# A change to a kernel

A Trainium2 kernel in Tile. Each change is traced through the code before it is run; then its result is given, and at the end why.

## The inputs

From the reference program:

~~~python
kernel_name = 'mk_seq_preln_d1_jaxref_r4_f6ece6'
~~~

The reference program's inputs, by name, type and shape:

~~~text
L0_attn_x: float32 [2, 2048, 256]
L0_attn_W1q: float32 [256, 256]
L0_attn_b1q: float32 [256]
L0_attn_W2q: float32 [256, 256]
L0_attn_b2q: float32 [256]
L0_attn_W1k: float32 [256, 256]
L0_attn_b1k: float32 [256]
L0_attn_W2k: float32 [256, 256]
L0_attn_b2k: float32 [256]
L0_attn_W1v: float32 [256, 256]
L0_attn_b1v: float32 [256]
L0_attn_W2v: float32 [256, 256]
L0_attn_b2v: float32 [256]
L0_attn_ln_w: float32 [256]
L0_attn_ln_b: float32 [256]
L0_ffn_tile_sigs: float32 [8, 32]
L0_ffn_W: float32 [8, 256, 256]
L0_ffn_b: float32 [8, 256]
~~~

## The kernel

This version passes the check below. Lines that stand in the diff are not repeated here, as marked.

~~~python
from contextlib import ExitStack
import numpy as np
import concourse.bass as bass
import concourse.tile as tile
from concourse import mybir
from concourse.bass import ds
from concourse._compat import with_exitstack
F32 = mybir.dt.float32
FR = mybir.dt.float32r
I32 = mybir.dt.int32
AF = mybir.ActivationFunctionType
ALU = mybir.AluOpType
AX = mybir.AxisListType
PSUM = bass.MemoryType.PSUM
DRAM = bass.MemoryType.DRAM
P = 128
B, T, D = 2, 2048, 256
NT = T // P
NE = 8
# ... lines 20 to 36 stand in the diff
    pool = ctx.enter_context(tc.tile_pool(name="pool", bufs=1))
    ps = ctx.enter_context(tc.tile_pool(name="ps", bufs=5, space=PSUM))
    pso = ctx.enter_context(tc.tile_pool(name="pso", bufs=2, space=PSUM))
    pss = ctx.enter_context(tc.tile_pool(name="pss", bufs=1, space=PSUM))
    dram = ctx.enter_context(tc.tile_pool(name="dram", bufs=1, space=DRAM))
    ncnt = [0]
    def t_(shape, dt, tag, bufs=1, pl=None):
        ncnt[0] += 1
        return (pl or pool).tile(shape, dt, tag=tag, name=f"{tag}_{ncnt[0]}", bufs=bufs)
    def mm_ps():
        return t_([P, 512], F32, "mm", 5, ps)
    def split(hi_eng, lo_eng, src, hi, lo):
        if hi_eng is nc.scalar:
            nc.scalar.copy(hi, src)
# ... lines 51 to 89 stand in the diff
    def stats(src, mv):
# ... lines 91 to 321 stand in the diff
        nc.vector.tensor_scalar(s2, sg, 0.0, None, op0=ALU.is_lt)
        nc.vector.tensor_tensor(s1, s1, s2, op=ALU.subtract)
        pm = mm_ps()
        for t in range(NT):
            nc.tensor.matmul(pm[:, t * NE : (t + 1) * NE], pe_t[t // GT][:, (t % GT) * P : (t % GT + 1) * P], s1, start=True, stop=True)
        W_ = NT * NE
        sc = t_([P, NT, NE], F32, "sc")
        nc.vector.tensor_copy(sc, pm[:, :W_].rearrange("p (t e) -> p t e", e=NE))
        mx = t_([P, NT], F32, "mx")
        nc.vector.tensor_reduce(mx, sc, axis=AX.X, op=ALU.max)
        eq = t_([P, NT, NE], F32, "eq")
        nc.vector.tensor_tensor(eq, sc, mx.unsqueeze(2).to_broadcast([P, NT, NE]), op=ALU.is_ge)
        ie = cs[:, C_IE : C_IE + NE]
        nc.vector.tensor_tensor(eq, eq, ie.unsqueeze(1).to_broadcast([P, NT, NE]), op=ALU.mult)
        mi = t_([P, NT], F32, "mi")
        nc.vector.tensor_reduce(mi, eq, axis=AX.X, op=ALU.min)
        oh = t_([P, NT, NE], F32, "oh")
        nc.vector.tensor_tensor(
            oh, mi.unsqueeze(2).to_broadcast([P, NT, NE]), ie.unsqueeze(1).to_broadcast([P, NT, NE]), op=ALU.is_equal
        )
        ix = t_([P, NT], F32, "ix")
# ... lines 343 to 366 stand in the diff
            pb = t_([P, n, NE], F32, "r_pb")
            rks = t_([P, n, NE], F32, "r_rks")
            ohs = t_([P, n, NE], F32, "r_ohs")
            i = 0
            while i < n:
                j = i
                while j + 1 < n and sgm[j + 1][1] == sgm[j][1] + 1:
                    j += 1
                a, w = sgm[i][1], j + 1 - i
                nc.vector.tensor_copy(pa[:, i : i + w, :], rk[:, 1, a : a + w, :])
                nc.vector.tensor_tensor(
                    rks[:, i : i + w, :], rk[:, 0, a : a + w, :], rk[:, 1, a : a + w, :], op=ALU.subtract
                )
                nc.vector.tensor_copy(ohs[:, i : i + w, :], oh[:, a : a + w, :])
                i = j + 1
            st = 1
            while st < n:
                nc.vector.tensor_copy(pb[:, :st, :], pa[:, :st, :])
                nc.vector.tensor_tensor(pb[:, st:, :], pa[:, st:, :], pa[:, : n - st, :], op=ALU.add)
                pa, pb = pb, pa
                st *= 2
            cnt = pa[:, n - 1, :]
            gt = t_([P, NE, n], F32, "r_gt")
            nc.vector.tensor_tensor(
                gt,
                cnt.unsqueeze(2).to_broadcast([P, NE, n]),
                cs[:, C_MT : C_MT + n].unsqueeze(1).to_broadcast([P, NE, n]),
                op=ALU.is_gt,
            )
            nbk = t_([P, NE], F32, "r_nbk")
            nc.vector.tensor_reduce(nbk, gt, axis=AX.X, op=ALU.add)
            ea = t_([P, NE], F32, "r_ea")
            eb = t_([P, NE], F32, "r_eb")
            nc.vector.tensor_copy(ea, nbk)
            for st in (1, 2, 4):
                nc.vector.tensor_copy(eb[:, :st], ea[:, :st])
                nc.vector.tensor_tensor(eb[:, st:], ea[:, st:], ea[:, : NE - st], op=ALU.add)
                ea, eb = eb, ea
            nc.vector.tensor_tensor(eb, ea, nbk, op=ALU.subtract)
            nc.vector.tensor_tensor(rks, rks, pa, op=ALU.add)
            nc.vector.scalar_tensor_tensor(
                rks, eb.unsqueeze(1).to_broadcast([P, n, NE]), float(P), rks, op0=ALU.mult, op1=ALU.add
            )
            nc.vector.tensor_tensor(rks, rks, ohs, op=ALU.mult)
            sf = t_([P, n], F32, "r_sf")
# ... lines 412 to 418 stand in the diff
                ea[0:1, :].unsqueeze(1).to_broadcast([1, nb, NE]),
                cs[0:1, C_BI : C_BI + nb].unsqueeze(2).to_broadcast([1, nb, NE]),
                op=ALU.is_le,
            )
            be = t_([1, nb], F32, "r_be")
            nc.vector.tensor_reduce(be, le, axis=AX.X, op=ALU.add)
# ... lines 425 to 476 stand in the diff
                oob_is_err=False,
# ... lines 478 to 519 stand in the diff
    "0x1.47ae140000000p-7", "0x1.7089340000000p-8", "0x1.9e7c660000000p-9", "0x1.d22a500000000p-10",
    "0x1.0624dc0000000p-10", "0x1.26d4280000000p-11", "0x1.4b96c00000000p-12", "0x1.74eea60000000p-13",
]
def _consts():
    c = np.zeros((P, C_W), np.float32)
    c[:, C_ID : C_ID + P] = np.eye(P)
    i = np.arange(P)
    c[:, C_MASK : C_MASK + P] = i[:, None] <= i[None, :]
    c[:, C_TRI : C_TRI + P] = i[:, None] < i[None, :]
# ... lines 529 to 534 stand in the diff
    ang = np.arange(T, dtype=np.float32)[:, None] * div
    pe = np.zeros((T, NPOS), np.float32)
    pe[:, 0::2] = np.sin(ang)
    pe[:, 1::2] = np.cos(ang)
    return c, rowid, np.ascontiguousarray(pe.T)
def kernel(**inputs):
    import concourse.bacc as _bacc
    from concourse.bass_utils import run_bass_kernel_spmd as _run
    a = {k: np.asarray(v) for k, v in inputs.items()}
    L = lambda n: a["L0_attn_" + n]
    cst, rowid, peT = _consts()
    arrays = {
        "x": L("x").reshape(B * T, D),
        "wmlp": np.stack([L("W1q"), L("W1k"), L("W1v"), L("W2q"), L("W2k"), L("W2v")]),
        "bcol": np.stack([L(n).reshape(2, P) for n in ("b1q", "b1k", "b1v", "b2q", "b2k")]).reshape(10, P).T,
        "brow": np.stack([L("b2v"), L("ln_w"), L("ln_b")]),
        "sigT": a["L0_ffn_tile_sigs"].T,
        "peT": peT,
        "wffn": a["L0_ffn_W"].transpose(0, 2, 1),
        "bffn": a["L0_ffn_b"],
        "cst": cst,
        "rowid": rowid,
    }
    arrays = {k: np.ascontiguousarray(v) for k, v in arrays.items()}
    nc = _bacc.Bacc("TRN2", target_bir_lowering=False, num_devices=1)
    args = [
        nc.dram_tensor(k, v.shape, mybir.dt.from_np(v.dtype), kind="ExternalInput").ap() for k, v in arrays.items()
    ]
    args.append(nc.dram_tensor("out", (B * T, D), F32, kind="ExternalOutput").ap())
    with tile.TileContext(nc) as tc:
        tile_kernel(tc, *args)
    r = _run(nc, [arrays], core_ids=[0])
    return r.results[0]["out"].reshape(B, T, D)
~~~

## The check

Each version is built for the chip and then run in the instruction-level simulator with its race detector on. The run must end, and the outputs must be finite and agree with the reference within bounds. A version can fail by a data race, a semaphore race, a deadlock, NaN or inf, wrong values, a read of memory that it has not written, or a refusal by the build. The simulator fills memory that was never written with NaN and refuses most reads of bytes that still belong to an earlier tile. Tile gives a tile its slot at its first write; tiles of one tag take their slots in the order in which the code first writes them, while other ready work may be reordered; a deadlock over slots is found when the kernel is built.

## Change 1, to the kernel above

~~~diff
--- before.py
+++ after.py
@@ -20,17 +20,20 @@
 NPOS = 32
 GT = 4
 GW = GT * P
+NG = B * T // GW
+GB = NG // B
+FAHEAD, FSTART = 4, 6
 EPS = 1e-5
 SCALE = 1.0 / float(np.sqrt(np.float32(256 * 512)))
 RW = 516
 OOB = 1 << 20
 SEGMENTS = [
-    [(0, t) for t in range(NT)],
-    [(1, t) for t in range(NT)],
+    [(0, t) for t in range(NT)] + [(1, t) for t in range(NT // 2)],
+    [(1, t) for t in range(NT // 2, NT)],
 ]
 NBLK = [len(s) + NE - 1 for s in SEGMENTS]
-C_ID, C_MASK, C_TRI, C_ONE, C_IE, C_MT, C_BI = 0, 128, 256, 384, 512, 520, 552
-C_W = C_BI + 40
+C_ID, C_MASK, C_TRI, C_ONE, C_IE, C_MT, C_BI, C_PI = 0, 128, 256, 384, 512, 520, 552, 592
+C_W = C_PI + NE - 1
 @with_exitstack
 def tile_kernel(ctx: ExitStack, tc: tile.TileContext, x, wmlp, bcol, brow, sigT, peT, wffn, bffn, cst, rowid, out):
     nc = tc.nc
@@ -51,39 +54,38 @@
         else:
             hi_eng.tensor_copy(hi, src)
         lo_eng.tensor_tensor(lo, src, hi, op=ALU.subtract)
-    x_tiles = {}
-    xflat = x
-    def load_x(g, per_chunk=False):
-        xt = t_([P, GT, D], F32, "x", 2)
-        src = xflat[g * GW : (g + 1) * GW, :].rearrange("(c p) d -> p c d", p=P)
-        if per_chunk:
-            for c in range(GT):
-                nc.sync.dma_start(xt[:, c, :], src[:, c, :])
-        else:
-            nc.sync.dma_start(xt, src)
-        x_tiles[g] = xt
-    load_x(0, True)
+    half = t_([P, 1], F32, "half")
+    nc.gpsimd.memset(half, -0.5)
+    warm = t_([P, 1], F32, "warm")
+    nc.scalar.activation(warm, half, AF.Gelu)
     cs = t_([P, C_W], F32, "cs")
-    nc.scalar.dma_start(cs, cst)
     ident = cs[:, C_ID : C_ID + P]
     maskT = cs[:, C_MASK : C_MASK + P]
     bc = t_([P, 10], F32, "bc")
-    nc.scalar.dma_start(bc, bcol)
-    half = t_([P, 1], F32, "half")
-    nc.gpsimd.memset(half, -0.5)
-    wh, wl = {}, {}
-    def load_w(m, eng_dma):
-        st = t_([P, 2, D], F32, "y", 3)
-        eng_dma.dma_start(st, wmlp[m].rearrange("(k p) n -> p k n", p=P))
-        h = t_([P, 2, D], FR, f"wh{m}")
-        l = t_([P, 2, D], FR, f"wl{m}")
-        split(nc.scalar, nc.vector, st, h, l)
-        wh[m], wl[m] = h, l
     rows_bc = t_([P, 3, D], F32, "rbc")
     bvc, lnw, lnb = rows_bc[:, 0, :], rows_bc[:, 1, :], rows_bc[:, 2, :]
+    now = [0]
+    due = {}
+    def later(n, f, *a):
+        due.setdefault(now[0] + n, []).append((f, a))
+    def slot(f, *a):
+        for g_, b_ in due.pop(now[0], []):
+            g_(*b_)
+        f(*a)
+        now[0] += 1
+    def idle():
+        pass
+    wst, wh, wl = {}, {}, {}
+    def load_w(m, eng):
+        wst[m] = t_([P, 2, D], F32, "y", 3)
+        eng.dma_start(wst[m], wmlp[m].rearrange("(k p) n -> p k n", p=P))
+    def split_w(m):
+        wh[m] = t_([P, 2, D], FR, f"wh{m}")
+        wl[m] = t_([P, 2, D], FR, f"wl{m}")
+        split(nc.scalar, nc.vector, wst[m], wh[m], wl[m])
     def rstd_of(mv, n):
-        r = t_([P, n], F32, f"rstd{n}", 3)
-        v = t_([P, n], F32, f"veps{n}", 3)
+        r = t_([P, n], F32, f"rstd{n}", 4)
+        v = t_([P, n], F32, f"veps{n}", 4)
         nc.vector.tensor_scalar_add(v, mv[:, :, 1], EPS)
         nc.gpsimd.tensor_tensor(r, v, half.to_broadcast([P, n]), op=ALU.pow)
         return r
@@ -91,231 +93,241 @@
         st = t_([P, 6], F32, "bst", 3)
         nc.vector.bn_stats(st, src)
         nc.vector.bn_aggr(mv, st)
-    xTs, xbs = {}, {}
-    def ln1(g, fine=False):
-        xt = x_tiles[g]
-        pT = [mm_ps() for _ in range(2)]
-        mv = t_([P, GT, 2], F32, "mv1", 2)
-        if fine:
-            rs = []
-            for c in range(GT):
-                stats(xt[:, c, :], mv[:, c, :])
-                rs.append(rstd_of(mv[:, c : c + 1, :], 1)[:, 0:1])
-        else:
-            for c in range(GT):
-                stats(xt[:, c, :], mv[:, c, :])
-            r4 = rstd_of(mv, GT)
-            rs = [r4[:, c : c + 1] for c in range(GT)]
-        for c in range(GT):
-            xn = t_([P, D], F32, "xn", 2)
-            nc.vector.tensor_scalar(xn, xt[:, c, :], mv[:, c, 0:1], rs[c], op0=ALU.subtract, op1=ALU.mult)
-            for k in range(2):
-                nc.tensor.transpose(pT[k][:, c * P : (c + 1) * P], xn[:, k * P : (k + 1) * P], ident)
-        xh, xl = [], []
-        for k in range(2):
-            h = t_([P, GW], FR, "xh", 3)
-            l = t_([P, GW], FR, "xl", 3)
-            split(nc.scalar, nc.vector, pT[k], h, l)
-            xh.append(h)
-            xl.append(l)
-        xTs[g] = (xh, xl)
-    def xb_of(g):
-        xt = x_tiles.pop(g)
-        xb = []
-        for c in range(GT):
-            b_ = t_([P, D], F32, "xb", 6)
-            nc.gpsimd.tensor_tensor(b_, xt[:, c, :], lnb, op=ALU.add)
-            xb.append(b_)
-        xbs[g] = xb
-    def mm6(po, lh, ll, rh, rl, first=True, last=True):
+    def mm6(po, lh, ll, rh, rl):
         seq = [(lh[0], rh[0]), (lh[1], rh[1]), (ll[0], rh[0]), (ll[1], rh[1]), (lh[0], rl[0]), (lh[1], rl[1])]
         for i, (a, b_) in enumerate(seq):
-            nc.tensor.matmul(po, a, b_, start=first and i == 0, stop=last and i == 5)
-    def layer1(g, m):
-        xh, xl = xTs[g]
-        hh, hl = [], []
-        for o in range(2):
-            pm = mm_ps()
-            osl = slice(o * P, (o + 1) * P)
-            mm6(pm, [wh[m][:, k, osl] for k in range(2)], [wl[m][:, k, osl] for k in range(2)], xh, xl)
-            h32 = t_([P, GW], F32, "f32", 4)
-            nc.scalar.activation(h32, pm, AF.Gelu, bias=bc[:, 2 * m + o : 2 * m + o + 1])
-            h = t_([P, GW], FR, "hh", 4)
-            l = t_([P, GW], FR, "hl", 4)
-            split(nc.vector, nc.gpsimd, h32, h, l)
-            hh.append(h)
-            hl.append(l)
-        return hh, hl
-    def layer2T(m, hh, hl, tag):
-        res = []
-        for o in range(2):
-            pm = mm_ps()
-            osl = slice(o * P, (o + 1) * P)
-            mm6(pm, [wh[m][:, k, osl] for k in range(2)], [wl[m][:, k, osl] for k in range(2)], hh, hl)
-            r = t_([P, GW], F32, tag, 2)
-            nc.scalar.activation(r, pm, AF.Identity, bias=bc[:, 2 * m + o : 2 * m + o + 1])
-            res.append(r)
-        return res
-    state = {}
-    def mlp(g):
-        hh, hl = layer1(g, 1)
-        k32 = layer2T(4, hh, hl, "k32")
-        hh, hl = layer1(g, 0)
-        q32 = layer2T(3, hh, hl, "q32")
-        qh, ql = [], []
+            nc.tensor.matmul(po, a, b_, start=i == 0, stop=i == 5)
+    G = [dict() for _ in range(NG)]
+    def load_x(g, per_chunk=False):
+        xt = t_([P, GT, D], F32, "x", 2)
+        src = x[g * GW : (g + 1) * GW, :].rearrange("(c p) d -> p c d", p=P)
+        if per_chunk:
+            for c in range(GT):
+                nc.sync.dma_start(xt[:, c, :], src[:, c, :])
+        else:
+            nc.sync.dma_start(xt, src)
+        G[g]["x"] = xt
+        G[g]["mv"] = t_([P, GT, 2], F32, "mv1", 2)
+        G[g]["r"] = [None] * GT
+        G[g]["xn"] = [None] * GT
+        G[g]["xb"] = [None] * GT
+    def ln1_stats(g, c, own=False):
+        d = G[g]
+        stats(d["x"][:, c, :], d["mv"][:, c, :])
+        if own:
+            d["r"][c] = rstd_of(d["mv"][:, c : c + 1, :], 1)[:, 0:1]
+    def ln1_rstd(g):
+        r4 = rstd_of(G[g]["mv"], GT)
+        G[g]["r"] = [r4[:, c : c + 1] for c in range(GT)]
+    def ln1_norm(g, c):
+        d = G[g]
+        d["xn"][c] = t_([P, D], F32, "xn", 4)
+        nc.vector.tensor_scalar(
+            d["xn"][c], d["x"][:, c, :], d["mv"][:, c, 0:1], d["r"][c], op0=ALU.subtract, op1=ALU.mult
+        )
+    def xb_of(g, c):
+        d = G[g]
+        d["xb"][c] = t_([P, D], F32, "xb", 6)
+        nc.gpsimd.tensor_tensor(d["xb"][c], d["x"][:, c, :], lnb, op=ALU.add)
+    def u_X(g, chunks=range(GT)):
+        d = G[g]
+        if "pT" not in d:
+            d["pT"] = [mm_ps() for _ in range(2)]
+        for c in chunks:
+            for k in range(2):
+                nc.tensor.transpose(d["pT"][k][:, c * P : (c + 1) * P], d["xn"][c][:, k * P : (k + 1) * P], ident)
+        if chunks[-1] == GT - 1:
+            d["xh"], d["xl"] = [], []
+            for k in range(2):
+                h = t_([P, GW], FR, "xh", 2)
+                l = t_([P, GW], FR, "xl", 2)
+                nc.scalar.copy(h, d["pT"][k])
+                d["xh"].append(h)
+                d["xl"].append(l)
+            later(1, X_lo, g)
+    def X_lo(g):
+        d = G[g]
         for k in range(2):
-            h = t_([P, GW], FR, "qh", 3)
-            l = t_([P, GW], FR, "ql", 3)
-            split(nc.vector, nc.vector, q32[k], h, l)
-            qh.append(h)
-            ql.append(l)
-        kth, ktl = [], []
-        for cp in range(2):
-            pm = mm_ps()
-            for j in range(2):
-                c = cp * 2 + j
-                for k in range(2):
-                    nc.tensor.transpose(pm[:, j * D + k * P : j * D + (k + 1) * P], k32[k][:, c * P : (c + 1) * P], ident)
-            h = t_([P, 2, D], FR, "kth", 3)
-            l = t_([P, 2, D], FR, "ktl", 3)
-            split(nc.scalar, nc.vector, pm.rearrange("p (j d) -> p j d", j=2), h, l)
-            for j in range(2):
-                kth.append(h[:, j, :])
-                ktl.append(l[:, j, :])
+            nc.vector.tensor_tensor(d["xl"][k], d["pT"][k], d["xh"][k], op=ALU.subtract)
+    def u_L1(g, m, o):
+        d = G[g]
+        pm = mm_ps()
+        osl = slice(o * P, (o + 1) * P)
+        mm6(pm, [wh[m][:, k, osl] for k in range(2)], [wl[m][:, k, osl] for k in range(2)], d["xh"], d["xl"])
+        h = t_([P, GW], FR, "hh", 4)
+        l = t_([P, GW], FR, "hl", 4)
+        h32 = t_([P, GW], F32, "f32", 4)
+        b1 = bc[:, 2 * m + o : 2 * m + o + 1]
+        nc.scalar.activation(h, pm, AF.Gelu, bias=b1)
+        nc.scalar.activation(h32, pm, AF.Gelu, bias=b1)
+        d.setdefault(("hh", m), []).append(h)
+        d.setdefault(("hl", m), []).append(l)
+        later(1, lambda: nc.vector.tensor_tensor(l, h32, h, op=ALU.subtract))
+    def u_L2(g, m, o):
+        d = G[g]
+        pm = mm_ps()
+        osl = slice(o * P, (o + 1) * P)
+        mm6(
+            pm,
+            [wh[m][:, k, osl] for k in range(2)],
+            [wl[m][:, k, osl] for k in range(2)],
+            d[("hh", m - 3)],
+            d[("hl", m - 3)],
+        )
+        r = t_([P, GW], F32, "q32" if m == 3 else "k32", 4 if m == 3 else 2)
+        nc.scalar.activation(r, pm, AF.Identity, bias=bc[:, 2 * m + o : 2 * m + o + 1])
+        d.setdefault("q" if m == 3 else "k", []).append(r)
+    def u_KT(g, cp):
+        d = G[g]
+        pm = mm_ps()
+        for j in range(2):
+            c = cp * 2 + j
+            for k in range(2):
+                nc.tensor.transpose(pm[:, j * D + k * P : j * D + (k + 1) * P], d["k"][k][:, c * P : (c + 1) * P], ident)
+        t32 = t_([P, 2, D], F32, "kt", 4)
+        nc.scalar.copy(t32, pm.rearrange("p (j d) -> p j d", j=2))
+        d.setdefault("kt", []).extend([t32[:, 0, :], t32[:, 1, :]])
+    def u_SC(g):
+        d = G[g]
         pm = mm_ps()
         for c in range(GT):
             csl = slice(c * P, (c + 1) * P)
             for k in range(2):
-                nc.tensor.matmul(pm[:, csl], k32[k][:, csl], q32[k][:, csl], start=k == 0, stop=k == 1)
-        s32 = t_([P, GT, P], F32, "f32", 4)
-        nc.vector.tensor_tensor(
-            s32, pm.rearrange("p (c i) -> p c i", c=GT), maskT.unsqueeze(1).to_broadcast([P, GT, P]), op=ALU.mult
-        )
-        sh = t_([P, GT, P], FR, "sh", 2)
-        sl = t_([P, GT, P], FR, "sl", 2)
-        split(nc.scalar, nc.gpsimd, s32, sh, sl)
-        hh, hl = layer1(g, 2)
-        vh, vl = [], []
-        for cp in range(2):
-            pm = mm_ps()
-            for j in range(2):
-                c = cp * 2 + j
-                csl = slice(c * P, (c + 1) * P)
-                mm6(
-                    pm[:, j * D : (j + 1) * D],
-                    [hh[k][:, csl] for k in range(2)],
-                    [hl[k][:, csl] for k in range(2)],
-                    [wh[5][:, k, :] for k in range(2)],
-                    [wl[5][:, k, :] for k in range(2)],
-                )
-            v32 = t_([P, 2, D], F32, "f32", 4)
-            nc.vector.scalar_tensor_tensor(
-                v32,
+                nc.tensor.matmul(pm[:, csl], d["k"][k][:, csl], d["q"][k][:, csl], start=k == 0, stop=k == 1)
+        s32 = t_([P, GT, P], F32, "s32", 2)
+        d["s"] = s32
+        later(
+            1,
+            lambda: nc.vector.tensor_tensor(
+                s32, pm.rearrange("p (c i) -> p c i", c=GT), maskT.unsqueeze(1).to_broadcast([P, GT, P]), op=ALU.mult
+            ),
+        )
+    def u_V(g, cp):
+        d = G[g]
+        pm = mm_ps()
+        for j in range(2):
+            csl = slice((cp * 2 + j) * P, (cp * 2 + j + 1) * P)
+            mm6(
+                pm[:, j * D : (j + 1) * D],
+                [d[("hh", 2)][k][:, csl] for k in range(2)],
+                [d[("hl", 2)][k][:, csl] for k in range(2)],
+                [wh[5][:, k, :] for k in range(2)],
+                [wl[5][:, k, :] for k in range(2)],
+            )
+        t32 = t_([P, 2, D], F32, "v32", 4)
+        d.setdefault("v", []).extend([t32[:, 0, :], t32[:, 1, :]])
+        later(
+            1,
+            lambda: nc.vector.scalar_tensor_tensor(
+                t32,
                 pm.rearrange("p (j d) -> p j d", j=2),
                 SCALE,
                 bvc.unsqueeze(1).to_broadcast([P, 2, D]),
                 op0=ALU.mult,
                 op1=ALU.add,
-            )
-            h = t_([P, 2, D], FR, "vh", 3)
-            l = t_([P, 2, D], FR, "vl", 3)
-            split(nc.scalar, nc.gpsimd, v32, h, l)
-            for j in range(2):
-                vh.append(h[:, j, :])
-                vl.append(l[:, j, :])
-        return dict(qh=qh, ql=ql, kth=kth, ktl=ktl, sh=sh, sl=sl, vh=vh, vl=vl)
-    def attn_chunk(g, c, m):
-        t = (g % 4) * GT + c
+            ),
+        )
+    state = {}
+    def u_PV(g, c):
+        d = G[g]
+        t = (g % GB) * GT + c
+        po = t_([P, D], F32, "po", 2, pso)
         csl = slice(c * P, (c + 1) * P)
-        po = t_([P, D], F32, "po", 2, pso)
-        nc.tensor.matmul(po, m["sh"][:, c, :], m["vh"][c], start=True, stop=False)
-        nc.tensor.matmul(po, m["sl"][:, c, :], m["vh"][c], start=False, stop=False)
-        nc.tensor.matmul(po, m["sh"][:, c, :], m["vl"][c], start=False, stop=t == 0)
+        nc.tensor.matmul(po, d["s"][:, c, :], d["v"][c], start=True, stop=t == 0)
         if t > 0:
-            Sh, Sl = state["hl"]
-            mm6(
-                po,
-                [m["qh"][k][:, csl] for k in range(2)],
-                [m["ql"][k][:, csl] for k in range(2)],
-                [Sh[:, k, :] for k in range(2)],
-                [Sl[:, k, :] for k in range(2)],
-                first=False,
-            )
-        if t < NT - 1:
-            if t == 0:
-                state["ps"] = t_([P, 2, D], F32, "st", 1, pss)
-            S = state["ps"]
             for k in range(2):
-                ksl = slice(k * P, (k + 1) * P)
-                prods = [(m["kth"][c], m["vh"][c]), (m["ktl"][c], m["vh"][c]), (m["kth"][c], m["vl"][c])]
-                for i, (a, b_) in enumerate(prods):
-                    nc.tensor.matmul(
-                        S[:, k, :],
-                        a[:, ksl],
-                        b_,
-                        start=t == 0 and k == 0 and i == 0,
-                        stop=i == 2,
-                        skip_group_check=True,
-                    )
-            Sh = t_([P, 2, D], FR, "Sh", 1)
-            Sl = t_([P, 2, D], FR, "Sl", 1)
-            split(nc.scalar, nc.vector, S, Sh, Sl)
-            state["hl"] = (Sh, Sl)
-        return po
-    def post_chunk(g, c, po):
-        b_, t = g // 4, (g % 4) * GT + c
+                nc.tensor.matmul(po, d["q"][k][:, csl], state["S"][:, k, :], start=False, stop=k == 1)
+        p = dict(po=po, t=t, b=g // GB, g=g, c=c)
+        post_0(p)
+        later(1, post_1, p)
+        later(2, post_2, p)
+        later(3, post_3, p)
+    def u_ST(g, c):
+        d = G[g]
+        t = (g % GB) * GT + c
+        if t == NT - 1:
+            return
+        if t == 0:
+            state["ps"] = t_([P, 2, D], F32, "st", 1, pss)
+        for k in range(2):
+            nc.tensor.matmul(
+                state["ps"][:, k, :],
+                d["kt"][c][:, k * P : (k + 1) * P],
+                d["v"][c],
+                start=t == 0 and k == 0,
+                stop=True,
+                skip_group_check=True,
+            )
+        state["S"] = t_([P, 2, D], F32, "S", 2)
+        nc.scalar.copy(state["S"], state["ps"])
+    def post_0(p):
+        t = p["t"]
+        br = p["br"] = t_([P, D], F32, "br", 3)
+        if p["b"] == 0:
+            nc.gpsimd.indirect_dma_start(
+                out=br,
+                out_offset=None,
+                in_=bffn,
+                in_offset=bass.IndirectOffsetOnAxis(ap=R["ix"][:, t : t + 1], axis=0),
+                bounds_check=NE - 1,
+                oob_is_err=False,
+            )
+            nc.sync.dma_start(bstage[t * P : (t + 1) * P, :], br)
+        else:
+            nc.sync.dma_start(br, bstage[t * P : (t + 1) * P, :])
+    def post_1(p):
         mv = t_([P, 1, 2], F32, "mvo", 3)
-        stats(po, mv[:, 0, :])
-        r = rstd_of(mv, 1)
-        u = t_([P, D], F32, "u", 2)
-        nc.vector.scalar_tensor_tensor(u, po, mv[:, 0, 0:1], lnw, op0=ALU.subtract, op1=ALU.mult)
-        x1 = t_([P, D], F32, "x1", 2)
-        nc.vector.scalar_tensor_tensor(x1, u, r[:, 0:1], xbs[g][c], op0=ALU.mult, op1=ALU.add)
-        mv2 = t_([P, 1, 2], F32, "mvp", 3)
-        stats(x1, mv2[:, 0, :])
-        r2 = rstd_of(mv2, 1)
-        rw = t_([P, RW], F32, "rw", 3)
-        nc.vector.tensor_scalar(rw[:, D : 2 * D], x1, mv2[:, 0, 0:1], r2[:, 0:1], op0=ALU.subtract, op1=ALU.mult)
-        br = t_([P, D], F32, "br", 2)
-        nc.sync.dma_start(br, bstage[t * P : (t + 1) * P, :])
-        nc.gpsimd.tensor_tensor(rw[:, 0:D], x1, br, op=ALU.add)
-        gt = b_ * NT + t
-        nc.vector.tensor_copy(rw[:, 512:516].bitcast(I32), rid[:, gt : gt + 1].to_broadcast([P, 4]))
-        seg, pos = where[(b_, t)]
+        stats(p["po"], mv[:, 0, :])
+        p["r"] = rstd_of(mv, 1)
+        p["u"] = t_([P, D], F32, "u", 2)
+        nc.vector.scalar_tensor_tensor(p["u"], p["po"], mv[:, 0, 0:1], lnw, op0=ALU.subtract, op1=ALU.mult)
+    def post_2(p):
+        x1 = p["x1"] = t_([P, D], F32, "x1", 2)
+        nc.vector.scalar_tensor_tensor(x1, p["u"], p["r"][:, 0:1], G[p["g"]]["xb"][p["c"]], op0=ALU.mult, op1=ALU.add)
+        mv = p["mv"] = t_([P, 1, 2], F32, "mvp", 3)
+        stats(x1, mv[:, 0, :])
+        p["r2"] = rstd_of(mv, 1)
+        rw = p["rw"] = t_([P, RW], F32, "rw", 3)
+        gt = p["b"] * NT + p["t"]
+        nc.vector.tensor_copy(rw[:, 2 * D : RW].bitcast(I32), R["rid"][:, gt : gt + 1].to_broadcast([P, RW - 2 * D]))
+        nc.gpsimd.tensor_tensor(rw[:, 0:D], x1, p["br"], op=ALU.add)
+    def post_3(p):
+        rw = p["rw"]
+        nc.vector.tensor_scalar(
+            rw[:, D : 2 * D], p["x1"], p["mv"][:, 0, 0:1], p["r2"][:, 0:1], op0=ALU.subtract, op1=ALU.mult
+        )
+        seg, pos = where[(p["b"], p["t"])]
+        scatter_row(seg, rw, R["slot"][seg][:, pos : pos + 1])
+    def scatter_row(seg, row, sl):
         ii = nc.gpsimd.indirect_dma_start(
             out=srt[seg],
-            out_offset=bass.IndirectOffsetOnAxis(ap=slots[seg][:, pos : pos + 1], axis=0),
-            in_=rw,
+            out_offset=bass.IndirectOffsetOnAxis(ap=sl, axis=0),
+            in_=row,
             in_offset=None,
             bounds_check=NBLK[seg] * P - 1,
             oob_is_err=False,
         )
-        tc.declare_no_dep(ii.ins, group=f"srt{seg}", reason="every token has a row of its own")
+        tc.declare_no_dep(ii.ins, group=f"srt{seg}", reason="every row is written once")
         tc.add_to_no_dep_group(f"srt{seg}", ii.ins)
     where = {}
     for s, sg in enumerate(SEGMENTS):
         for i, bt in enumerate(sg):
             where[bt] = (s, i)
-    rid = t_([P, B * NT], I32, "rid")
+    R = dict(rid=t_([P, B * NT], I32, "rid"), slot=[], pad=[], be=[])
     srt = [dram.tile([NBLK[s] * P, RW], F32, tag=f"srt{s}", name=f"srt{s}") for s in range(len(SEGMENTS))]
     bstage = dram.tile([T, D], F32, tag="bstage", name="bstage")
-    slots, bes = [], []
-    def routing():
-        nc.sync.dma_start(rid, rowid)
-        zt = t_([P, RW], F32, "rw", 3)
-        nc.vector.memset(zt[:, :512], 0.0)
-        nc.vector.memset(zt[:, 512:516].bitcast(I32), OOB)
-        for s in range(len(SEGMENTS)):
-            nc.sync.dma_start(
-                srt[s].rearrange("(n p) c -> p n c", p=P),
-                zt.unsqueeze(1).to_broadcast([P, NBLK[s], RW]),
-            )
-        pe_t = []
+    zt = t_([P, RW], F32, "zt")
+    sg = t_([NPOS, NE], F32, "sg")
+    pe_t = []
+    def route_loads():
+        nc.sync.dma_start(R["rid"], rowid)
+        nc.sync.dma_start(sg, sigT)
         for i in range(T // GW):
-            pe_t.append(t_([NPOS, GW], F32, "f32", 4))
+            pe_t.append(t_([NPOS, GW], F32, "q32", 4))
             nc.sync.dma_start(pe_t[i], peT[:, i * GW : (i + 1) * GW])
-        sg = t_([NPOS, NE], F32, "sg")
-        nc.sync.dma_start(sg, sigT)
+        nc.gpsimd.memset(zt[:, : 2 * D], 0.0)
+        nc.gpsimd.memset(zt[:, 2 * D : RW].bitcast(I32), OOB)
+    def u_route():
         s1 = t_([NPOS, NE], F32, "s1")
         s2 = t_([NPOS, NE], F32, "s2")
         nc.vector.tensor_scalar(s1, sg, 0.0, None, op0=ALU.is_gt)
@@ -343,24 +355,20 @@
         nc.vector.tensor_scalar_add(ix, mi, float(NE))
         ixi = t_([P, NT], I32, "ixi")
         nc.vector.tensor_copy(ixi, ix)
-        for t in range(NT):
-            bt = t_([P, D], F32, "br", 2)
-            nc.gpsimd.indirect_dma_start(
-                out=bt,
-                out_offset=None,
-                in_=bffn,
-                in_offset=bass.IndirectOffsetOnAxis(ap=ixi[:, t : t + 1], axis=0),
-                bounds_check=NE - 1,
-                oob_is_err=False,
-            )
-            nc.sync.dma_start(bstage[t * P : (t + 1) * P, :], bt)
+        R["ix"], R["oh"] = ixi, oh
+    def u_rank():
+        oh = R["oh"]
+        W_ = NT * NE
         pm = mm_ps()
         ohf = oh.rearrange("p t e -> p (t e)")
         nc.tensor.matmul(pm[:, 0:W_], cs[:, C_TRI : C_TRI + P], ohf, start=True, stop=True)
         nc.tensor.matmul(pm[:, W_ : 2 * W_], cs[:, C_ONE : C_ONE + P], ohf, start=True, stop=True)
         rk = t_([P, 2, NT, NE], F32, "rk")
         nc.vector.tensor_copy(rk, pm[:, : 2 * W_].rearrange("p (a t e) -> p a t e", a=2, e=NE))
-        for s, sgm in enumerate(SEGMENTS):
+        R["rk"] = rk
+    def route_seg(s):
+        sgm, oh, rk = SEGMENTS[s], R["oh"], R["rk"]
+        if True:
             n = len(sgm)
             nb = NBLK[s]
             pa = t_([P, n, NE], F32, "r_pa")
@@ -412,7 +420,34 @@
             nc.vector.tensor_reduce(sf, rks, axis=AX.X, op=ALU.add)
             si = t_([P, n], I32, f"si{s}")
             nc.vector.tensor_copy(si, sf)
-            slots.append(si)
+            R["slot"].append(si)
+            npad = NE - 1
+            cn = t_([P, NE], F32, "r_cn")
+            nc.vector.tensor_copy(cn, cnt)
+            pd = t_([P, NE], F32, "r_pd")
+            nc.vector.scalar_tensor_tensor(pd, nbk, float(P), cn, op0=ALU.mult, op1=ALU.subtract)
+            pin = pd
+            for st in (1, 2, 4):
+                pn = t_([P, NE], F32, f"r_pn{st}")
+                nc.vector.tensor_copy(pn[:, :st], pin[:, :st])
+                nc.vector.tensor_tensor(pn[:, st:], pin[:, st:], pin[:, : NE - st], op=ALU.add)
+                pin = pn
+            nc.vector.tensor_tensor(pd, pin, pd, op=ALU.subtract)
+            pq = t_([P, npad, NE], F32, "r_pq")
+            pi = cs[:, C_PI : C_PI + npad]
+            nc.vector.tensor_tensor(
+                pq,
+                pd.unsqueeze(1).to_broadcast([P, npad, NE]),
+                pi.unsqueeze(2).to_broadcast([P, npad, NE]),
+                op=ALU.is_le,
+            )
+            nc.vector.tensor_tensor(pq, pq, cn.unsqueeze(1).to_broadcast([P, npad, NE]), op=ALU.mult)
+            pf = t_([P, npad], F32, "r_pf")
+            nc.vector.tensor_reduce(pf, pq, axis=AX.X, op=ALU.add)
+            nc.vector.tensor_tensor(pf, pf, pi, op=ALU.add)
+            pint = t_([P, npad], I32, f"pint{s}")
+            nc.vector.tensor_copy(pint, pf)
+            R["pad"].append(pint)
             le = t_([1, nb, NE], F32, "r_le")
             nc.vector.tensor_tensor(
                 le,
@@ -425,52 +460,67 @@
             nc.vector.tensor_scalar(be, be, float(NE - 1), float(D), op0=ALU.min, op1=ALU.mult)
             bi = t_([1, nb], I32, f"bi{s}")
             nc.vector.tensor_copy(bi, be)
-            bes.append(bi)
-    fh = [t_([P, NE, D], FR, f"fh{k}") for k in range(2)]
-    fl = [t_([P, NE, D], FR, f"fl{k}") for k in range(2)]
-    def load_ffn():
-        for e in range(NE):
-            st = t_([P, 2, D], F32, "y", 3)
-            nc.sync.dma_start(st, wffn[e].rearrange("(k p) n -> p k n", p=P))
-            for k in range(2):
-                split(nc.scalar, nc.gpsimd, st[:, k, :], fh[k][:, e, :], fl[k][:, e, :])
-    def ffn_pair(s, b0):
-        n = min(2, NBLK[s] - b0)
-        bt = t_([P, 2, RW], F32, "fb", 2)
-        nc.sync.dma_start(bt[:, :n, :], srt[s][b0 * P : (b0 + n) * P, :].rearrange("(j p) c -> p j c", p=P))
+            R["be"].append(bi)
+    fh = t_([P, 2, NE, D], FR, "fh")
+    fl = t_([P, 2, NE, D], FR, "fl")
+    fst = {}
+    def ffn_load(e):
+        fst[e] = t_([P, 2, D], F32, "y", 3)
+        nc.sync.dma_start(fst[e], wffn[e].rearrange("(k p) n -> p k n", p=P))
+    def ffn_split(e):
+        split(nc.scalar, nc.vector, fst[e], fh[:, :, e, :], fl[:, :, e, :])
+    def F_load(f):
+        s, b0 = f["s"], f["b0"]
+        n = f["n"] = min(2, NBLK[s] - b0)
+        f["bt"] = t_([P, 2, RW], F32, "fb", 4)
+        nc.sync.dma_start(f["bt"][:, :n, :], srt[s][b0 * P : (b0 + n) * P, :].rearrange("(j p) c -> p j c", p=P))
+    def u_FT(f):
+        n, bt = f["n"], f["bt"]
         pT = mm_ps()
         for j in range(n):
             for k in range(2):
                 nc.tensor.transpose(
                     pT[:, (j * 2 + k) * P : (j * 2 + k + 1) * P], bt[:, j, D + k * P : D + (k + 1) * P], ident
                 )
-        xh = t_([P, 512], FR, "fxh", 1)
-        xl = t_([P, 512], FR, "fxl", 1)
-        split(nc.scalar, nc.vector, pT[:, : n * D], xh[:, : n * D], xl[:, : n * D])
+        f["xh"] = t_([P, 512], FR, "fxh", 2)
+        f["xl"] = t_([P, 512], FR, "fxl", 2)
+        nc.scalar.copy(f["xh"][:, : n * D], pT[:, : n * D])
+        later(
+            1,
+            lambda: nc.vector.tensor_tensor(
+                f["xl"][:, : n * D], pT[:, : n * D], f["xh"][:, : n * D], op=ALU.subtract
+            ),
+        )
+    def u_FM(f):
+        n, bt, s, b0 = f["n"], f["bt"], f["s"], f["b0"]
         pm = mm_ps()
         for j in range(n):
             e = nc.values_load(
-                bes[s][0:1, b0 + j : b0 + j + 1],
+                R["be"][s][0:1, b0 + j : b0 + j + 1],
                 engines=(mybir.EngineType.PE,),
                 min_val=0,
                 max_val=(NE - 1) * D,
                 skip_runtime_bounds_check_because="limited to the last expert where it is computed",
             )
-            lh = [xh[:, (j * 2 + k) * P : (j * 2 + k + 1) * P] for k in range(2)]
-            ll = [xl[:, (j * 2 + k) * P : (j * 2 + k + 1) * P] for k in range(2)]
             mm6(
                 pm[:, j * D : (j + 1) * D],
-                lh,
-                ll,
-                [fh[k].rearrange("p e o -> p (e o)")[:, ds(e, D)] for k in range(2)],
-                [fl[k].rearrange("p e o -> p (e o)")[:, ds(e, D)] for k in range(2)],
-            )
+                [f["xh"][:, (j * 2 + k) * P : (j * 2 + k + 1) * P] for k in range(2)],
+                [f["xl"][:, (j * 2 + k) * P : (j * 2 + k + 1) * P] for k in range(2)],
+                [fh[:, k, :, :].rearrange("p e o -> p (e o)")[:, ds(e, D)] for k in range(2)],
+                [fl[:, k, :, :].rearrange("p e o -> p (e o)")[:, ds(e, D)] for k in range(2)],
+            )
+        f["pm"] = pm
+        later(1, F_out, f)
+    def F_out(f):
+        n, bt = f["n"], f["bt"]
         y = t_([P, 2, D], F32, "y", 3)
-        nc.vector.tensor_tensor(y[:, :n, :], pm[:, : n * D].rearrange("p (j d) -> p j d", d=D), bt[:, :n, 0:D], op=ALU.add)
+        nc.vector.tensor_tensor(
+            y[:, :n, :], f["pm"][:, : n * D].rearrange("p (j d) -> p j d", d=D), bt[:, :n, 0:D], op=ALU.add
+        )
         for j in range(n):
             ii = nc.gpsimd.indirect_dma_start(
                 out=out,
-                out_offset=bass.IndirectOffsetOnAxis(ap=bt[:, j, 512:513].bitcast(I32), axis=0),
+                out_offset=bass.IndirectOffsetOnAxis(ap=bt[:, j, 2 * D : 2 * D + 1].bitcast(I32), axis=0),
                 in_=y[:, j, :],
                 in_offset=None,
                 bounds_check=B * T - 1,
@@ -478,42 +528,128 @@
             )
             tc.declare_no_dep(ii.ins, group="out", reason="every token has a row of its own")
             tc.add_to_no_dep_group("out", ii.ins)
-    load_w(1, nc.scalar)
-    load_w(4, nc.scalar)
-    load_w(0, nc.scalar)
-    load_w(3, nc.scalar)
-    load_w(2, nc.scalar)
-    load_w(5, nc.scalar)
-    nc.sync.dma_start(rows_bc, brow.unsqueeze(0).to_broadcast([P, 3, D]))
-    nc.vector.tensor_scalar_mul(bvc, bvc, SCALE)
-    ln1(0, True)
-    xb_of(0)
-    load_x(1)
-    pend = []
-    m = mlp(0)
-    routing()
-    for g in range(8):
-        if g + 1 < 8:
-            ln1(g + 1)
-        if g == 1:
-            load_ffn()
+        if f["next"]:
+            F_load(f["next"])
+    seg_end = {s: (sg_[-1][0] * NT + sg_[-1][1]) // GT for s, sg_ in enumerate(SEGMENTS)}
+    blocks = {s: [dict(s=s, b0=b0) for b0 in range(0, NBLK[s], 2)] for s in seg_end}
+    def expert_units(fs):
+        u = []
+        for i, f in enumerate(fs):
+            f["next"] = fs[i + FAHEAD] if i + FAHEAD < len(fs) else None
+            u.append((u_FT, f))
+            if i > 0:
+                u.append((u_FM, fs[i - 1]))
+        u.append((u_FM, fs[-1]))
+        return u
+    def spread(a, b):
+        r, j = [], 0
+        for i, x_ in enumerate(a):
+            r.append(x_)
+            while j < len(b) and (j + 1) * (len(a) + 1) <= (i + 1) * (len(b) + 1):
+                r.append(b[j])
+                j += 1
+        return r + b[j:]
+    with tc.manual_schedule():
+        load_x(0, True)
+        nc.scalar.dma_start(cs[:, 0:P], cst[:, 0:P])
+        nc.scalar.dma_start(bc, bcol)
+        load_w(1, nc.scalar)
+        load_w(0, nc.sync)
+        load_w(4, nc.scalar)
+        nc.scalar.activation(warm, half, AF.Gelu)
+        nc.sync.dma_start(rows_bc, brow.unsqueeze(0).to_broadcast([P, 3, D]))
+        nc.sync.dma_start(cs[:, P:], cst[:, P:])
         for c in range(GT):
-            po = attn_chunk(g, c, m)
-            post_chunk(g, c, po)
-            if g >= 4 and pend:
-                if len(pend) > 4:
-                    ffn_pair(*pend.pop(0))
-        if g == 3:
-            pend = [(0, b0) for b0 in range(0, NBLK[0], 2)]
-        if g + 1 < 8:
-            xb_of(g + 1)
-            if g + 2 < 8:
-                load_x(g + 2)
-            m = mlp(g + 1)
-    for p_ in pend:
-        ffn_pair(*p_)
-    for b0 in range(0, NBLK[1], 2):
-        ffn_pair(1, b0)
+            ln1_stats(0, c, True)
+            if c > 0:
+                ln1_norm(0, c - 1)
+        ln1_norm(0, GT - 1)
+        split_w(1)
+        route_loads()
+        fpend = []
+        for it in range(-1, NG):
+            n, g = it + 1, it
+            M = []
+            if n < NG:
+                M = [(u_L1, n, 1, 0), (u_L1, n, 1, 1), (u_L1, n, 0, 0), (u_L1, n, 0, 1), (u_L2, n, 4, 0)]
+                M += [(u_L2, n, 4, 1), (u_L1, n, 2, 0), (u_L1, n, 2, 1), (u_L2, n, 3, 0), (u_L2, n, 3, 1)]
+                M += [(u_KT, n, 0), (u_KT, n, 1), (u_V, n, 0)]
+                if n + 1 < NG:
+                    M += [(u_X, n + 1)]
+                M += [(u_V, n, 1), (u_SC, n)]
+            A = []
+            if g >= 0:
+                for c in range(GT):
+                    A.append([(u_PV, g, c), (u_ST, g, c)])
+            side = {}
+            def beside(i, f, *a):
+                side.setdefault(i, []).append((f, a))
+            if it == -1:
+                M.insert(0, (u_X, 0))
+                M.insert(3, (u_route,))
+                M.insert(5, (u_rank,))
+                for i, m in ((1, 0), (3, 4), (6, 2), (8, 3), (10, 5)):
+                    beside(i, split_w, m)
+                    if m != 0 and m != 4:
+                        beside(i - 4, load_w, m, nc.sync)
+                beside(2, load_x, 1)
+                beside(9, lambda: nc.vector.tensor_scalar_mul(bvc, bvc, SCALE))
+                beside(14, route_seg, 0)
+                beside(16, route_seg, 1)
+            if n < NG:
+                for c, i in enumerate((5, 6, 11, 14) if it >= 0 else (8, 9, 10, 11)):
+                    beside(i, xb_of, n, c)
+                if n + 1 < NG:
+                    if it >= 0:
+                        beside(0, load_x, n + 1)
+                    o = 11 if it >= 0 else 7
+                    for c in range(GT):
+                        beside(o + c, ln1_stats, n + 1, c)
+                        beside(o + 5 + c // 2, ln1_norm, n + 1, c)
+                    beside(o + 3, ln1_rstd, n + 1)
+            if it in (0, 1):
+                for i in range(4):
+                    e = 4 * it + i
+                    beside(5 * i, ffn_load, e)
+                    beside(5 * i + 4, ffn_split, e)
+            if it in (2, 3):
+                for i in range(NE - 1):
+                    beside(2 * i, lambda s, j: scatter_row(s, zt, R["pad"][s][:, j : j + 1]), it - 2, i)
+            units = []
+            if M:
+                for i, u in enumerate(M):
+                    units.append(u)
+                    if A and i in (1, 4, 7, 11):
+                        units += A.pop(0)
+            units += [u for a in A for u in a]
+            for s, e_ in seg_end.items():
+                if it == e_ + 1:
+                    fpend = expert_units(blocks[s])
+                    for i in range(FAHEAD):
+                        beside(FSTART + i, F_load, blocks[s][i])
+            if fpend:
+                k = min(len(fpend), 12 if M else 10)
+                fu, fpend = fpend[:k], fpend[k:]
+                units = units[:8] + spread(units[8:], fu) if M else spread(units, fu)
+            for i, u in enumerate(units):
+                for f, a in side.pop(i, []):
+                    f(*a)
+                slot(*u)
+            for i in sorted(side):
+                for f, a in side[i]:
+                    f(*a)
+        for u in fpend:
+            slot(*u)
+        for s, e_ in seg_end.items():
+            if e_ + 1 >= NG:
+                while due:
+                    slot(idle)
+                for f in blocks[s][:FAHEAD]:
+                    F_load(f)
+                for u in expert_units(blocks[s]):
+                    slot(*u)
+        while due:
+            slot(idle)
 _DIV = [
     "0x1.0000000000000p+0", "0x1.1feb340000000p-1", "0x1.43d1360000000p-2", "0x1.6c310e0000000p-3",
     "0x1.9999980000000p-4", "0x1.ccab820000000p-5", "0x1.030dc40000000p-5", "0x1.235a740000000p-6",
@@ -529,6 +665,7 @@
     c[:, C_ONE : C_ONE + P] = 1.0
     c[:, C_IE : C_IE + NE] = np.arange(NE) - NE
     c[:, C_MT : C_MT + 32] = np.arange(32) * P
+    c[:, C_PI : C_PI + NE - 1] = np.arange(NE - 1)[None, :] * P + i[:, None]
     c[:, C_BI : C_BI + 40] = np.arange(40)
     rowid = (np.arange(B * NT)[None, :] * P + i[:, None]).astype(np.int32)
     div = np.array([float.fromhex(h) for h in _DIV], np.float32)
~~~

### Trace

**Step 1. Hunks in order.**
- Constants: `NG`=8, `GB`=4, `FAHEAD, FSTART = 4, 6`. `SEGMENTS` becomes 24 and 8 tiles, so `NBLK` is 31 and 15. `C_PI`=592, `C_W`=599.
- Preamble: `warm`, the `later`/`slot` machinery, `load_w` apart from `split_w`, `rstd`/`veps` with 4 buffers.
- The main units `u_X`, `u_L1`, `u_L2`, `u_KT`, `u_SC`, `u_V`, `u_PV`, `u_ST`. The attention operands become plain F32. Tags `kt`, `v32`, `s32`, `S` are new.
- `post_0..3`: the bias gather moves here, with `bstage` written in batch 0 and read in batch 1.
- Routing: the zero fill of `srt` is removed. Pad indices `pint{s}` and scatters of `zt` replace it.
- Experts: `fh`/`fl` are single tiles, `fb` has 4 buffers, `fxh`/`fxl` 2.
- Driver inside `tc.manual_schedule()`.
- `_consts` fills `C_PI`.

**Step 2. Segment lists.** Does the jump (0,15)→(1,0) break the copy loop? The test `sgm[j + 1][1] == sgm[j][1] + 1` gives 0 == 16, false. The runs are therefore a=0,w=16, then a=0,w=8. Segment 1 gives a=8,w=8. The prefix passes are st=1,2,4,8,16 for n=24. `C_MT` holds 32 values and `C_BI` 40, against 24 and 31 needed.

**Step 3. Is every row of `srt` written without the fill?** Rows total (n+7)·128 and tokens n·128, leaving 896 pads = 7·128, matching `npad = NE - 1`. `pd` = nbk·128 − cnt, scanned by st=1,2,4 through separate tiles, then made exclusive by `pin - pd`. The row of pad q is q plus the sum of cnt_e where excl_e ≤ q. Inside expert e's pad this gives tokens through e plus q, which starts at block start + cnt_e, as required. An expert with zero pad shares its excl with the next, and both are counted, correctly. Beyond the last expert all eight count, giving rows up to 895 + n·128, the final row. The map is one to one, so `reason="every row is written once"` holds. `C_PI` holds j·128+i, the right q.

**Step 4. Are pads and tokens scattered before the loads?** Pads of segment 0 are at `it`=2 and those of segment 1 at `it`=3, at indices 0..12. `seg_end` is 23//4=5 and 31//4=7. At `it`=5 units number 24: PV sits at 2, 7, 12, 18. `post_3` of chunk 3 therefore comes at slot 21, before `it`=6 and its `F_load` at index 6. Segment 1 loads come after `while due: slot(idle)`. The read follows the scatters in program order. The no-dep declaration concerns scatters in a group, as it did for the tokens before.

**Step 5. Prologue order, `it`=-1.** M after inserts: X0(0), L1 1,0(1), 1,1(2), route(3), L1 0,0(4), rank(5), L1 0,1(6), L2 4(7,8), L1 2(9,10), L2 3(11,12), KT(13,14), V(15), X1(16), V(17), SC(18).
Splits are 0 at 1, 4 at 3, 2 at 6, 3 at 8, 5 at 10, each before its use at 4, 7, 9, 11, 15. The `y` slots: w1 is split before load 2 (index 2), w0 before load 3 (4), w4 before load 5 (6). `load_x` 1 is at 2, stats at 7..10, rstd at 10 after the fourth stats, norms at 12,13, X1 at 16. `bvc` is scaled at 9, before V. `route_seg` at 14 and 16 has `rk` from slot 5.

**Step 6. Deferred writes.** Could `xl` be read before `X_lo`? `slot` runs due work before `f`, so X_lo precedes the next L1. The `hl` of L1 2,1 lands at the next slot, and V is later still. The mask product of SC runs at unit 0 of the next trip, and PV 0 is at unit 2. The second V half lands at SC's slot. All are in time.

**Step 7. Slot cycles under program order.**
- `hh`/`hl` (4): the fifth, L1 2,0, follows both L2 4. The ninth follows the previous V.
- `xh` (2): X at M13 follows L1 2,1 at M7.
- `q32` (4): two of g live through PV3, plus two new. The earlier `pe_t` tiles are read at route(3), before L2 3.
- `k32` (2): SC of g precedes L2 4 of n.
- `kt`, `v32` (4) and `s32`, `S` (2) hold two groups, or two states.
- `xb` (6): the seventh is at index 11 and needs `post_2` of PV0, at slot 4. The eighth is at 14 and needs slot 9.
- `x` (2): load at `it`≥0 follows the last `xb_of` of that buffer.
No allocation needs a release that is written after it.

**Step 8. Last trips.** At `it`=6 there are 23 units and 12 expert units. With len(a)=15, the first FT lands at position 10, after loads 0..3 at 6..9, and FT1 at 12. `F_out` of f loads f+4 only after its own reads of `bt`, so 4 buffers of `fb` suffice. `fxh` (2): FM i precedes FT i+2. At `it`=7 PVs are at least two slots apart: `u` is read one slot after its write, and `x1`, `mvp` likewise. Odd blocks take n=1 with slices to 256.

**Step 9. PSUM.** Banks are 5+2+1 = 8. PV opens with `start=True` and closes before ST, which has another bank. In ST at t=0, k=0 starts and clears the bank's bits, so k=1 overwrites, as the Trainium skill's page "PSUM — Partial Sum Buffer" states. Each `po` is closed before `post_1` reads it. The vector operations take one PSUM tensor each, and gpsimd takes none.

**Step 10. Operands and space.** PV and ST pair F32 with F32; mm6 pairs FR with FR, now with `h` produced by an activation writing FR. `fh[:, k, :, :]` is contiguous, and `ds(e, D)` peaks at 1792+256=2048. Main tags sum to 197,148 bytes; routing and small tags add about 9.6 KB, roughly 206,800 of about 212,800. That leaves about 6 KB.

**Step 11. Bias rows.** `post_0` in batch 0 gathers with `R["ix"]`, set in the prologue, and stores to `bstage`. Batch 1 reads the same t rows, all written by g=3. `br` is read at `post_2`, with 3 buffers.

**Step 12. Forecast.** No fault was found. The riskiest new access is the `F_load` of `srt` without a prior fill; the pad formula with `nc.vector.tensor_tensor(pf, pf, pi, op=ALU.add)` closes it. The remaining doubt is how the builder treats the manual schedule. A pass is expected.

Verdict before the run: it passes the check (chance of passing: 80 in 100).

### Result

The version passed the check.

## Why change 1 passed

A near version deadlocked:

~~~text
DeadlockException: Deadlock detected!
Tile fb_1011_3311 (needed by I-3312, InstDMACopy from kernel.py::476) is waiting for a slot of tag 'fb' of pool 'pool' (bufs=4); all of that tag's slots are held by fb_1001_3259, fb_957_3083, fb_966_3112, fb_979_3172.
If the tiles on a line above must be live at the same time, raise bufs= for their tag or give some of them another tag.
  line 712, in kernel: with tile.TileContext(nc) as tc:
~~~

From that version to this one:

~~~diff
--- before.py
+++ after.py
@@ -23,5 +23,5 @@
 NG = B * T // GW
 GB = NG // B
-FAHEAD, FSTART = 3, 6
+FAHEAD, FSTART = 4, 6
 EPS = 1e-5
 SCALE = 1.0 / float(np.sqrt(np.float32(256 * 512)))
@@ -529,12 +529,13 @@
             tc.declare_no_dep(ii.ins, group="out", reason="every token has a row of its own")
             tc.add_to_no_dep_group("out", ii.ins)
+        if f["next"]:
+            F_load(f["next"])
     seg_end = {s: (sg_[-1][0] * NT + sg_[-1][1]) // GT for s, sg_ in enumerate(SEGMENTS)}
     blocks = {s: [dict(s=s, b0=b0) for b0 in range(0, NBLK[s], 2)] for s in seg_end}
-    loaded = [0]
     def expert_units(fs):
         u = []
         for i, f in enumerate(fs):
-            nxt = fs[i + FAHEAD] if i + FAHEAD < len(fs) else None
-            u.append((u_FT, f, nxt))
+            f["next"] = fs[i + FAHEAD] if i + FAHEAD < len(fs) else None
+            u.append((u_FT, f))
             if i > 0:
                 u.append((u_FM, fs[i - 1]))
@@ -634,30 +635,18 @@
                 for f, a in side.pop(i, []):
                     f(*a)
-                if u[0] is u_FT and u[2] is not None:
-                    F_load(u[2])
-                slot(u[0], *(u[1:2] if u[0] is u_FT else u[1:]))
+                slot(*u)
             for i in sorted(side):
                 for f, a in side[i]:
                     f(*a)
+        for u in fpend:
+            slot(*u)
         for s, e_ in seg_end.items():
             if e_ + 1 >= NG:
-                k = 8
-                for u in fpend[:0]:
-                    pass
-                head_, fpend = fpend, []
-                for i, u in enumerate(head_):
-                    if i == len(head_) - FAHEAD or (i == 0 and len(head_) < FAHEAD):
-                        pass
-                    if u[0] is u_FT and u[2] is not None:
-                        F_load(u[2])
-                    slot(u[0], *(u[1:2] if u[0] is u_FT else u[1:]))
-                while len(due):
+                while due:
                     slot(idle)
-                for i in range(FAHEAD):
-                    F_load(blocks[s][i])
+                for f in blocks[s][:FAHEAD]:
+                    F_load(f)
                 for u in expert_units(blocks[s]):
-                    if u[0] is u_FT and u[2] is not None:
-                        F_load(u[2])
-                    slot(u[0], *(u[1:2] if u[0] is u_FT else u[1:]))
+                    slot(*u)
         while due:
             slot(idle)
~~~

The riskiest place is the `fb` ring, which has 4 buffers. Here `F_load` runs for blocks 0 to 3 ahead of the first `u_FT`. Block f+4 is loaded only by `if f["next"]: F_load(f["next"])`, at the end of `F_out(f)`. By then the add that reads `bt[:, :n, 0:D]` and the scatters that read its index column are already written, so the slot of block f can be freed without anything later.

The near version loaded block i+3 before the slot of `u_FT` for block i. Three early loads, the load before FT0 and the load before FT1 make five tiles.

The message fits a wait for an `fb` slot. `fb_1011_3311` waits, while `fb_957_3083`, `fb_966_3112`, `fb_979_3172` and `fb_1001_3259` hold all 4. The counters in these names, set against the `t_` calls between the loads, map them to blocks 7 and 3 to 6; the message does not name blocks.

The deciding rule comes from the code and the message: under `tc.manual_schedule()`, a tile's first write must not come before the last use of the tile whose slot it needs if that use depends on work written after that first write on the same engine. The build stopped, so nothing reached a chip.

The trace in hindsight. Step 8 decided it: four early loads, then block f+4 loaded only after `F_out` of f has read its `bt`, so 4 buffers suffice. Step 6 is false in its positions for the last trips, without harm. At `it`=6 an expert unit follows the second V and another follows SC, so the second V half and the mask product are written in those slots. At `it`=7 `M` is empty and PV 0 is unit 0, not unit 2. Both writes still come before PV 0. Recounted and right: 24 units at `it`=5 with PV at 2, 7, 12, 18; 23 units at `it`=6 with FT0 at position 10 and FT1 at 12; 896 pads; main tags of 197,148 bytes. Steps 6 to 8 rest on a guess that `tc.manual_schedule()` keeps the written order, since the builder's code is not printed. The pass settles that the build finds slots and space and that the pad rows suffice for this input. It settles nothing about the chip.

To carry over. When loads are hoisted ahead in a manually ordered schedule, count the tiles of the tag first written before the oldest one's last reader is written, deferred readers included, and compare that with `bufs`.
